# A change to a kernel

A Trainium2 kernel in Tile. Each change is traced through the code before it is run; then its result is given, and at the end why.

## The inputs

From the reference program:

~~~python
kernel_name = 'mk_gnn_resnorm_d1_gnn_r8_658456'
_drawn_inputs = setup_inputs
def setup_inputs(seed: int=0):
    np.random.seed(seed)
    _w = jnp.asarray
    def _rec_inputs():
        import jax
        import jax.numpy as jnp
        _gk = jax.random.key(seed)
        x = -0.0005121 + 1.001 * jax.random.normal(jax.random.fold_in(_gk, 1), (12500, 64), jnp.float32)
        src = jax.random.randint(jax.random.fold_in(_gk, 2), (400000,), 0, 12500, jnp.int32)
        dst = jnp.minimum((12500 * jax.random.uniform(jax.random.fold_in(_gk, 3), (400000,)) ** 2.0).astype(jnp.int32), 99999)
        _o = jnp.argsort(dst, stable=True)
        src = src[_o]
        dst = dst[_o]
        edge_attr_64 = -9.77346e-05 + 0.999888 * jax.random.normal(jax.random.fold_in(_gk, 12), (400000, 64), jnp.float32)
        return (x, src, dst, edge_attr_64)
    x, src, dst, edge_attr_64 = _rec_inputs()
    def _L0_gnn_setup():
        import jax, jax.numpy as jnp
        import numpy as np
        N_NODES = 6250
        N_EDGES = 100000
        NDIM_IN = 64
        EDIM = 64
        NDIM_OUT = 64
        key = jax.random.key(seed)
        ks = jax.random.split(key, 8)
        def xav(k, shape):
            fan_in, fan_out = (shape[0], shape[-1])
            std = np.sqrt(2.0) * np.sqrt(2.0 / (fan_in + fan_out))
            return jax.random.normal(k, shape, dtype=jnp.float32) * std
        return {'nfeats': jax.random.normal(ks[0], (N_NODES, NDIM_IN), dtype=jnp.float32), 'efeats': jax.random.normal(ks[1], (N_EDGES, EDIM), dtype=jnp.float32), 'W_ne': xav(ks[2], (NDIM_IN + EDIM, NDIM_OUT)), 'W_attn': xav(ks[3], (2 * NDIM_IN + EDIM, 1)), 'b_attn': jnp.zeros((1,), dtype=jnp.float32), 'W_out': xav(ks[4], (NDIM_IN + NDIM_OUT, NDIM_OUT)), 'src': jax.random.randint(ks[5], (N_EDGES,), 0, N_NODES, dtype=jnp.int64 if jax.config.jax_enable_x64 else jnp.int32), 'dst': jax.random.randint(ks[6], (N_EDGES,), 0, N_NODES, dtype=jnp.int64 if jax.config.jax_enable_x64 else jnp.int32)}
    _L0_gnn_all = _L0_gnn_setup()
    _L0_gnn_in = {k: v for k, v in _L0_gnn_all.items() if k in ('W_ne', 'W_attn', 'b_attn', 'W_out')}
    del _L0_gnn_all
    return {'x': x, 'src': src, 'dst': dst, 'edge_attr_64': edge_attr_64, 'L0_gnn_W_ne': _L0_gnn_in['W_ne'], 'L0_gnn_W_attn': _L0_gnn_in['W_attn'], 'L0_gnn_b_attn': _L0_gnn_in['b_attn'], 'L0_gnn_W_out': _L0_gnn_in['W_out']}
def setup_inputs(seed=0):
    import zlib
    import numpy as np
    out = dict(_drawn_inputs(seed))
    spreads = {}
    factors = {}
    for name, (base, spread) in spreads.items():
        noise = np.random.default_rng([zlib.crc32(name.encode()), seed]).standard_normal(out[name].shape)
        drawn = base * np.exp(spread * noise) if base else spread * noise
        out[name] = jnp.asarray(drawn.astype(out[name].dtype))
    for name, factor in factors.items():
        out[name] = (out[name] * factor).astype(out[name].dtype)
    return out
~~~

## The kernel

This version passes the check below. Parts that the changes do not touch are left out, as marked.

~~~python
from contextlib import ExitStack, nullcontext
import concourse.bass as bass
import concourse.tile as tile
from concourse import mybir
from concourse.bass import ds
from concourse.masks import make_identity
from concourse._compat import with_exitstack
F32 = mybir.dt.float32
I32 = mybir.dt.int32
AF = mybir.ActivationFunctionType
OP = mybir.AluOpType
AX = mybir.AxisListType
P = 128
T = 4
GE = P * T
# ... lines 16 to 21 left out
S = 48
BG = 32
SG = 4
BS = 16
HQ = 4
EW = 65
ZB = 8
HB = 5
RING = 3072
NBC = 4
LATE = 8.0
NOW = 2
BF16 = mybir.dt.bfloat16
EngineType = mybir.EngineType
def sorted_path(ctx, tc, x, dst, idx, edge, w_ne, w_attn, b_attn, w_out, out, flag):
    nc = tc.nc
    N, D = x.shape
    E = edge.shape[0]
    NB = (N + P - 1) // P
    NFULL = N // P
    TAIL = N - NFULL * P
    NG = idx.shape[0]
    REST = E - (NG - 1) * GE
    RP = REST // T
    assert REST == P and NG % BG
    within = "a destination is a node"
    const = ctx.enter_context(tc.tile_pool(name="const", bufs=1))
    dram = ctx.enter_context(tc.tile_pool(name="dram", bufs=1, space=bass.MemoryType.DRAM))
    ident = const.tile([P, P], F32, name="ident")
# ... lines 51 to 57 stand in the diff
        sizes.insert(0, min(left, BS))
        left -= sizes[0]
    starts = [sum(sizes[:k]) for k in range(len(sizes))]
    def width(g):
        q = min(1.0, (g + 1) / NG)
        return min(S, int(42 * q + 7) // 4 * 4)
    widths = [width(b0 + G) for b0, G in zip(starts, sizes)]
    eps_col = const.tile([P, 1], F32, name="eps_col")
    nc.vector.memset(eps_col, EPS)
    d3s = [const.tile([P, P + 2], I32, name=f"edges_of{i}") for i in range(2)]
    mrows = [const.tile([1, 2, P + 2], F32, name=f"tops{i}") for i in range(2)]
    srows = [const.tile([1, 2, P + 2], F32, name=f"dens{i}") for i in range(2)]
    for i in range(2):
        nc.vector.memset(d3s[i], N)
# ... lines 72 to 75 left out
    wout = const.tile([D, 2, D], F32, name="wout")
    slots0 = const.tile([P, S], F32, name="slots0")
    nc.gpsimd.iota(slots0, pattern=[[1, S]], base=0, channel_multiplier=0,
                   allow_small_or_imprecise_dtypes=True)
    acc = const.tile([P, RING + S], F32, name="acc")
    xall = const.tile([P, NB, EW], F32, name="xall")
    table = dram.tile([NB * P, EW], F32, name="table")
    SD = (NB * P + 2 * S - 1) // S * S
    sdflat = dram.tile([SD], F32, name="sdflat")
    wins = [dram.tile([P, S], F32, name=f"wins{k}") for k in range((NG + P - 1) // P)]
    d0i = const.tile([1, NG], I32, name="d0i")
    lates = const.tile([P, len(sizes)], F32, name="lates")
    d0b = const.tile([P, NG], F32, name="d0b")
    fars = const.tile([P, len(sizes)], F32, name="fars")
    ups = const.tile([P, len(sizes)], F32, name="ups")
    earlies = const.tile([P, len(sizes)], F32, name="earlies")
    both = const.tile([P, D], F32, name="both")
    scrap_row = const.tile([1, 1], F32, name="scrap_row")
    loop = ExitStack()
    chunks = loop.enter_context(tc.tile_pool(name="chunks", bufs=2))
    feats = loop.enter_context(tc.tile_pool(name="feats", bufs=ZB))
    tiny = loop.enter_context(tc.tile_pool(name="tiny", bufs=2))
    psum = loop.enter_context(tc.tile_pool(name="psum", bufs=2, space=bass.MemoryType.PSUM))
    def cut(bank, *widths):
        at, out_ = 0, []
        for w in widths:
            out_.append(bank[:, at:at + w])
            at += w
        assert at <= 512
        return out_
    fixed = psum.tile([P, 512], F32, name="fixed", bufs=1)
    slots, w_edge, alpha, win, ysum, scrap = cut(fixed, S, D, T * BG, SG * S, SG * T, 8)
    w_edge = w_edge.unsqueeze(1)
    alpha0 = alpha
    alpha = alpha.rearrange("p (t g) -> p t g", t=T)
    win = win.rearrange("p (g s) -> p g s", g=SG)
    ysum = ysum.rearrange("p (g t) -> p g t", g=SG)
    soft = psum.tile([P, 512], F32, name="soft", bufs=1)
    yraw, ev, scan1, scan2 = cut(soft, T * BG, P, P, P)
    yraw = yraw.rearrange("p (t g) -> p t g", t=T)
    lines = psum.tile([P, 512], F32, name="lines", bufs=1)
    ends, ini, farp, w_src = cut(lines, 2 * P, 4, P + 1, D)
    ends = ends[0:1].rearrange("o (k i) -> o k i", k=2)
    pps = psum.tile([P, 512], F32, name="pps", bufs=1)
    pp, pens, w_dst = cut(pps, T * BS, 2 * P, D)
    pp = pp.rearrange("p (t g) -> p t g", t=T)
    pens = pens[0:1].rearrange("o (k i) -> o k i", k=2)
    def listed(k):
        g0, G = starts[k], sizes[k]
        srcs = chunks.tile([P, BS, 2 * T], I32, name="srcs", bufs=3)
        last = g0 + G == NG
        if last:
            nc.vector.memset(srcs, 0)
            nc.sync.dma_start(out=srcs[0:RP, G - 1], in_=idx[NG - 1, P - RP:P])
        for a in range(0, G - last, SG if k == 0 else G):
            b = min(a + (SG if k == 0 else G), G - last)
            nc.sync.dma_start(out=srcs[:, a:b], in_=idx[g0 + a:g0 + b].rearrange("g p c -> p g c"))
        return srcs
    def as_floats(k, srcs):
        G = sizes[k]
        nc.scalar.activation(pp[:, :, 0:G], srcs[:, 0:G, T:2 * T].rearrange("p g t -> p t g"), AF.Copy)
    def slots_of(k):
        g0, G = starts[k], sizes[k]
        drel = chunks.tile([P, T, BG], F32, name="drel", bufs=3)
        nc.vector.tensor_tensor(drel[:, :, 0:G], pp[:, :, 0:G],
                                d0b[:, g0:g0 + G].unsqueeze(1).to_broadcast([P, T, G]), op=OP.subtract)
        if g0 + G == NG:
            nc.vector.memset(drel[RP:2 * RP, :, G - 1:G], -1.0)
            nc.vector.memset(drel[2 * RP:P, :, G - 1:G], -1.0)
        nc.vector.tensor_reduce(fars[:, k:k + 1], drel[:, :, 0:G], axis=AX.XY, op=OP.max)
        nc.vector.tensor_scalar(fars[:, k:k + 1], fars[:, k:k + 1], 1.0 - widths[k], None, op0=OP.add)
        return drel
    def edges(g0, n):
        ze = feats.tile([P, SG, T, D], F32, name="ze", bufs=3)
        whole = min(n, NG - 1 - g0)
        if whole:
# ... lines 152 to 158 stand in the diff
    def gather(g0, n, srcs, b0, plain):
# ... lines 160 to 168 stand in the diff
    fetched, early = {}, {}
    def ahead_of(g0, n, b0):
        Sk = widths[starts.index(b0)]
        ze = early.pop(g0) if g0 in early else edges(g0, n)
        wrow = tiny.tile([P, SG, S], F32, name="wrow")[:, :, 0:Sk]
        for k in range(g0 // P, (g0 + n - 1) // P + 1):
            a, b1 = max(g0, k * P), min(g0 + n, (k + 1) * P)
            by = nc.sync if b0 else nc.scalar
# ... lines 177 to 208 stand in the diff
    def to_line(line, col):
        nc.tensor.transpose(in_order(line), col, ident)
    def to_col(col, line):
        nc.tensor.transpose(col, line, ident[0:1, 0:1])
    def turned(table_):
        line = tiny.tile([1, 2, P], F32, name="line")
        nc.scalar.activation(line.rearrange("o k (h g) -> o k h g", h=HQ),
                             table_[:, :, 0:P].rearrange("o k (g h) -> o k h g", h=HQ), AF.Copy)
        for i in range(2):
            to_col(ini[:, i:i + 1], line[:, i, :])
    def neighbours(k):
        g0, G = starts[k], sizes[k]
        d3 = d3s[k % 2]
        last = g0 + G == NG
        if k and G < BS:
            nc.vector.memset(d3, N)
        n = G - 1 if last else G
        for h in range(HQ):
            r0 = 0
            if g0 == 0 and h == 0:
                nc.vector.memset(d3[0:1, 0:1], -1)
                nc.sync.dma_start(out=d3[0:1, 1:P + 2], in_=dst[0:P + 1].unsqueeze(0))
                r0 = 1
            if n > r0:
                at = dst[(g0 + r0) * GE + h * P - 1:(g0 + r0) * GE + h * P]
                nc.sync.dma_start(out=d3[h * BG + r0:h * BG + n, :],
                                  in_=bass.AP(at.tensor, at.offset, [[GE, n - r0], [1, P + 2]]))
        if last:
            nc.sync.dma_start(out=d3[n:n + 1, 0:P + 1], in_=dst[E - P - 1:E].unsqueeze(0))
    def between(k):
        d3 = d3s[k % 2]
        far = rows.tile([P, P + 2], F32, name="far")
        nc.scalar.activation(far, d3, AF.Copy, scale=FAR)
        nc.scalar.activation(farp, d3[:, 0:P + 1], AF.Copy, scale=FAR)
        nfar = tiny.tile([P, 1], F32, name="nfar")
        nc.scalar.activation(nfar, d3[:, P + 1:P + 2], AF.Copy, scale=-FAR)
        step = rows.tile([P, P + 1], F32, name="step", bufs=2)
        nc.vector.tensor_tensor_reduce(step, farp, far[:, 1:P + 2], 1.0, -3e38, OP.subtract, OP.max, ups[:, k:k + 1])
# ... lines 247 to 257 left out
    def lines_of(step, same, pen, mask):
        rw = tiny.tile([1, 4, P], F32, name="rw")
        nc.scalar.activation(rw[:, 0:2, :], pens, AF.Copy)
        nc.scalar.activation(rw[:, 2:4, :], pens, AF.Relu, bias=1.0)
        return step, same, pen, mask, rw
    def softmax(k, about, carry, fill):
        G = sizes[k]
        first = k == 0
        R = HQ * G
# ... lines 267 to 278 left out
        nc.vector.transpose(er.rearrange("r t q -> r (t q)"), yraw.rearrange("p t g -> p (t g)"))
        ev3 = ev.rearrange("r (q t) -> r q t", t=T)
        nc.scalar.activation(ev3, er.rearrange("r t q -> r q t"), AF.Copy)
        nc.vector.scalar_tensor_tensor(ev3, er.rearrange("r t q -> r q t"), SLOPE, ev3, op0=OP.mult, op1=OP.max)
# ... lines 283 to 285 left out
        nc.scalar.activation(bnd, scan2[:, 0:P:P - 1], AF.Copy)
# ... lines 287 to 300 left out
        if not first:
            over = tiny.tile([1, 2], F32, name="over")
            nc.vector.tensor_scalar(over[:, 0:1], rtm[:, 0:1], top[:, 0:1], 0.0, op0=OP.subtract, op1=OP.max)
            nc.scalar.activation(over[:, 1:2], over[:, 0:1], AF.Exp, scale=-1.0)
            nc.scalar.activation(den[:, 0:1], carry[1], AF.Copy, scale=over[:, 1:2])
        nc.vector.tensor_tensor_scan(scan1, same[:, 0:P], ev, 0.0, OP.mult, OP.add)
        nc.vector.tensor_tensor_scan(scan2[:, ::-1], same[:, 1:P + 1][:, ::-1], scan1[:, ::-1], 0.0, OP.mult, OP.max)
        bnd = rows.tile([P, 2], F32, name="bnd")
        nc.scalar.activation(bnd, scan2[:, 0:P:P - 1], AF.Copy)
# ... lines 310 to 312 left out
        nc.vector.tensor_tensor_scan(rts[:, 0:R][:, ::-1], rw[:, 3, 0:R][:, ::-1], ends[:, 1, 0:R][:, ::-1],
                                     0.0, OP.mult, OP.add)
        nc.vector.tensor_tensor_scan(den[:, 1:P + 1], rw[:, 2, :], ends[:, 0, :], den[:, 0:1] if not first else 0.0, OP.mult, OP.add)
        turned(srow)
        fill()
        nc.vector.scalar_tensor_tensor(scan1, mask[:, 1, :], ini[:, 1:2], scan2, op0=OP.mult, op1=OP.add)
        nc.vector.scalar_tensor_tensor(scan2, mask[:, 0, :], ini[:, 0:1], scan1, op0=OP.mult, op1=OP.add)
# ... lines 320 to 322 left out
        nc.vector.tensor_tensor(al.rearrange("r t q -> r q t"), ev.rearrange("r (q t) -> r q t", t=T),
                                share.rearrange("r (q t) -> r q t", t=T), op=OP.mult)
        nc.vector.transpose(alpha0, al.rearrange("r t q -> r (t q)"))
        fac = None
        if not first:
            both_ = scrap[0:1, 0:1]
            nc.vector.tensor_scalar(both_, rts[:, 0:1], den[:, 0:1], None, op0=OP.add)
            part = tiny.tile([1, 1], F32, name="part")
            nc.vector.reciprocal(part, both_)
            keep = tiny.tile([1, 1], F32, name="keep")
            nc.scalar.activation(keep, part, AF.Copy, scale=den[:, 0:1])
            to_col(ini[:, 2:3], keep.to_broadcast([1, P]))
            fac = ini[:, 2:3]
        return fac, (top[:, R:R + 1], den[:, R:R + 1])
# ... lines 337 to 351 stand in the diff
                    nc.tensor.matmul(pg[:, g, :], zx[:, g, t, 1:EW + D], w[:, g, t, :],
# ... lines 353 to 359 stand in the diff
        _, vs = nc.values_load_multi_w_load_instructions(
            d0i[0:1, g0:g0 + n], engines=(EngineType.DVE,), min_val=0, max_val=RING - 1,
            skip_runtime_bounds_check_because=within)
        for g in range(n):
            if g == 0 and fac is not None:
                a1 = acc[:, ds(vs[0], 1)]
                nc.vector.tensor_scalar(a1, a1, fac, None, op0=OP.mult)
            ag = acc[:, ds(vs[g], Sk)]
            nc.vector.tensor_tensor(ag, ag, pg[:, g, :], op=OP.add)
    CB = 7
    before = ExitStack()
    pre = before.enter_context(tc.tile_pool(name="pre", bufs=2))
    attn = pre.tile([P, 3 * D], F32, name="attn", bufs=1)
    nc.scalar.dma_start(out=attn, in_=w_attn.rearrange("k o -> o k").to_broadcast([P, 3 * D]))
    nc.scalar.dma_start(out=b_col, in_=b_attn.unsqueeze(0).to_broadcast([P, 1]))
    nc.scalar.dma_start(out=wne, in_=w_ne)
    nc.scalar.dma_start(out=wout, in_=w_out.rearrange("(h k) o -> k h o", h=2))
    lists = {0: listed(0)}
    xts = []
    for c0 in range(0, NB, CB):
        c1 = min(c0 + CB, NB)
        f1 = min(c1, NFULL)
        xt = xall[:, c0:c1, :]
        if c1 > NFULL:
            nc.vector.memset(xt[:, NFULL - c0:NB - c0, :], 0.0)
            nc.sync.dma_start(out=xt[0:TAIL, NFULL - c0, 1:EW], in_=x[NFULL * P:N, :])
        if f1 > c0:
            nc.sync.dma_start(
                out=xt[:, 0:f1 - c0, 1:EW],
                in_=x[c0 * P:f1 * P, :].rearrange("(b p) f -> p b f", p=P))
        xts.append(xt)
# ... lines 391 to 395 left out
    wks = [const.tile([P, S], F32, name=f"wk{k}") for k in range(NW)]
    nc.scalar.activation(w_dst, attn[:, D:2 * D], AF.Copy)
    nc.scalar.activation(w_src, attn[:, 0:D], AF.Copy)
    nc.scalar.activation(fixed[:, 0:S], slots0, AF.Copy)
    nc.scalar.activation(fixed[:, S:S + D], attn[:, 2 * D:3 * D], AF.Copy)
    nc.vector.memset(yraw, 0.0)
    with before:
        def window(k):
            nc.gpsimd.indirect_dma_start(
                out=wks[k], out_offset=None, in_=sdflat.rearrange("(r s) -> r s", s=S),
                in_offset=bass.IndirectOffsetOnAxis(ap=d0p[:, k:k + 1], axis=1))
        def dots(c0, c1, by, to):
            prod = pre.tile([P, 2 * CB, D], F32, name="prod")
            n = c1 - c0
            nc.vector.tensor_tensor(prod[:, :n, :], xall[:, c0:c1, 1:EW],
                                    by.unsqueeze(1).to_broadcast([P, n, D]), op=OP.mult)
            nc.vector.tensor_reduce(to, prod[:, :n, :], axis=AX.X, op=OP.add)
# ... lines 413 to 415 left out
        nc.scalar.dma_start(out=sdflat[NB * P:SD].unsqueeze(0), in_=zero)
        nc.sync.dma_start(out=d0p[:, 0:NW - 1], in_=dst[0:(NW - 1) * P * GE].rearrange("(k p e) -> p k e", p=P, e=GE)[:, :, 0])
        nc.sync.dma_start(out=d0p[0:NG - (NW - 1) * P, NW - 1:NW],
                          in_=dst[(NW - 1) * P * GE:E].rearrange("(e o) -> e o", o=1)[0:E - (NW - 1) * P * GE:GE, :])
        with tc.manual_schedule(engines={EngineType.DVE, EngineType.Pool, EngineType.Activation, EngineType.PE, EngineType.SP}):
            lots0 = [(g0, min(SG, sizes[0] - g0)) for g0 in range(0, sizes[0], SG)]
# ... lines 422 to 425 left out
            psd = psum.tile([P, SG, P], F32, name="pg", bufs=4)[0:NB, 0, :]
            nc.tensor.transpose(psd, sd, ident)
# ... lines 428 to 439 left out
            d0f = pre.tile([1, NG], F32, name="d0f", bufs=1)
            nc.vector.tensor_copy(d0f, d0i)
            for g0 in range(0, NG, 3 * P):
                n = min(3 * P, NG - g0)
                pb = psum.tile([P, SG, P], F32, name="pg", bufs=4).rearrange("p k n -> p (k n)")
                nc.tensor.matmul(pb[:, :n], ones_row, d0f[:, g0:g0 + n], start=True, stop=True)
                nc.scalar.activation(d0b[:, g0:g0 + n], pb[:, :n], AF.Copy)
            turns_ = pre.tile([1, NG], F32, name="turns_", bufs=1)
            for r in range(RING, N, RING):
                nc.vector.tensor_scalar(turns_, d0f, float(RING), -float(RING), op0=OP.is_ge, op1=OP.mult)
                nc.vector.tensor_tensor(d0i if r + RING >= N else d0f, turns_, d0f, op=OP.add)
            window(0)
            ahead += [gather(g0, n, lists[0], 0, True) for g0, n in lots0[-1:]]
            for k in range(1, NW):
                window(k)
        last_of_front = nc.vector.memset(scrap_row, 0.0).ins
    work = loop.enter_context(tc.tile_pool(name="work", bufs=2))
    rows = loop.enter_context(tc.tile_pool(name="rows", bufs=1))
    with tc.issue_after(last_of_front):
        nc.vector.memset(acc, 0.0)
    pwt = psum.tile([P, SG, P], F32, name="pg", bufs=4)
    nc.tensor.transpose(pwt[0:D, 0, :], wne, ident)
    wt = work.tile([D, NBC, P], F32, name="xtt", bufs=3)
# ... lines 463 to 468 stand in the diff
            nc.tensor.transpose(pxt[0:D, j, :], xall[:, c0 + j, 1:EW], ident)
        return c0, pxt
    def finish1(c0, pxt):
        n = min(NBC, NB - c0)
# ... lines 473 to 484 stand in the diff
            nc.tensor.matmul(po[:, j, :], acc[:, a0 + j * P:a0 + (j + 1) * P], both, start=False, stop=True)
        cleaned.append(c0 + n)
        return c0, po
    def finish3(c0, po, more=True):
        n = min(NBC, NB - c0)
        nf = min(n, NFULL - c0)
        a0 = c0 * P % RING
        if c0 * P + RING < N:
            nc.vector.memset(acc[:, a0:a0 + n * P], 0.0)
        nc.vector.scalar_tensor_tensor(po, po, 0.0, xall[:, c0:c0 + n, 1:EW], op0=OP.max, op1=OP.add)
        mean = tiny.tile([P, NBC], F32, name="mean")[:, 0:n]
        nc.vector.tensor_reduce(mean, po, axis=AX.X, op=OP.add)
        nc.vector.scalar_tensor_tensor(po, mean.unsqueeze(2).to_broadcast([P, n, D]), -1.0 / D, po, op0=OP.mult, op1=OP.add)
        sq = work.tile([P, NBC, D], F32, name="sq", bufs=2)
        nc.scalar.activation(sq[:, 0:n, :], po, AF.Square)
        var = tiny.tile([P, NBC], F32, name="var")[:, 0:n]
        nc.vector.tensor_reduce(var, sq[:, 0:n, :], axis=AX.X, op=OP.add)
        nc.scalar.activation(var, var, AF.Sqrt, scale=1.0 / D, bias=eps_col)
        if more:
            nc.scalar.activation(scrap_row[:, 0:1], ones_row[:, 0:1], AF.Exp)
        nc.vector.reciprocal(var, var)
        yo = work.tile([P, NBC, D], F32, name="yo", bufs=2)
        nc.vector.tensor_tensor(yo[:, 0:n, :], po, var.unsqueeze(2).to_broadcast([P, n, D]), op=OP.mult)
        if nf:
# ... lines 509 to 515 stand in the diff
    for c0 in range(0, NB, NBC):
        share = min(1.0, (c0 + NBC) * P / N) ** 0.5
        need = E * share + LATE * (E * share * (1.0 - share)) ** 0.5 + GE / 4
        while k + 1 < len(sizes) and starts[k + 1] * GE < need:
            k += 1
        due[k].append(c0)
    nc.vector.memset(earlies, 0.0)
    with loop:
        carry = None
        done = []
        lots = [[(g0, min(SG, b0 + G - g0)) for g0 in range(b0, b0 + G, SG)] for b0, G in zip(starts, sizes)]
        for k, parts in enumerate(ENDS, len(sizes) - len(ENDS)):
            lots[k] = [(starts[k] + sum(parts[:i]), n) for i, n in enumerate(parts)]
        flat = [(g0, n, b0) for b0, lot in zip(starts, lots) for g0, n in lot]
        follows = {flat[i][0]: flat[i + 1] for i in range(len(flat) - 1)}
        sums = []
        def add_up(most=SG * BG):
            while sums and most:
                g0, n, pg, b0, fac = sums.pop(0)
                add_in(g0, n, pg, b0, fac)
                most -= 1
# ... lines 537 to 545 stand in the diff
                k, g0, n, zx, w, b0, g, pg = later[0]
                pg = bank(k) if pg is None else pg
                upto = min(n, g + SG // 2)
                products(k, pg, zx, w, range(g, upto))
                later[0][6:] = [upto, pg]
                if upto == n:
                    later.pop(0)
                    behind.append((g0, n, pg, b0, None))
        def meanwhile():
            add_up(1)
            some_products()
        with tc.manual_schedule(engines={EngineType.PE, EngineType.DVE, EngineType.Activation, EngineType.SP}):
            ready = {}
            for k in range(2):
                as_floats(k, lists[k])
                ready[k] = slots_of(k)
            about = between(0)
            at_ends(*about)
            nc.scalar.dma_start(out=wins[0], in_=wks[0])
            ahead_of(*flat[0])
# ... lines 566 to 571 stand in the diff
                    lists[k + 2] = listed(k + 2)
                if k + 1 < len(sizes):
                    neighbours(k + 1)
                tiles = [ahead.pop(0) if ahead else gather(g0, n, srcs, b0, k == 0) for g0, n in lots[k]]
                parts = []
                after = None
                for i, (g0, n) in enumerate(lots[k]):
                    if g0 in follows:
                        ahead_of(*follows[g0])
                    if k == 0 and i == len(lots[k]) - 1:
                        for j in range(1, NW):
                            m = min(P, NG - j * P)
                            nc.sync.dma_start(out=wins[j][0:m, :], in_=wks[j][0:m])
                    hot = scores(g0, n, tiles[i], drel, b0, k == 0)
                    parts.append((g0, n, tiles[i], hot))
                    if i == 0:
# ... lines 588 to 594 stand in the diff
                            after = between(k + 1)
# ... lines 596 to 606 stand in the diff
                    at_ends(*about)
# ... lines 608 to 620 stand in the diff
                    else:
# ... lines 622 to 650 stand in the diff
    E = edge.shape[0]
    NB = (N + P - 1) // P
    NFULL = N // P
    TAIL = N - NFULL * P
    NG = idx.shape[0]
    NSLOT = U + LOOK
    RW = D + 2
    AW = D + RW
    const = ctx.enter_context(tc.tile_pool(name="const", bufs=1))
    dram = ctx.enter_context(tc.tile_pool(name="dram", bufs=1, space=bass.MemoryType.DRAM))
    ident = const.tile([P, P], F32, name="ident")
    make_identity(nc, ident)
    attn = const.tile([P, 3 * D], F32, name="attn")
    nc.sync.dma_start(out=attn, in_=w_attn.rearrange("k o -> o k").to_broadcast([P, 3 * D]))
    b_col = const.tile([P, 1], F32, name="b_col")
    nc.sync.dma_start(out=b_col, in_=b_attn.unsqueeze(0).to_broadcast([P, 1]))
# ... lines 667 to 669 left out
    wout = const.tile([D, 2, D], F32, name="wout")
    nc.scalar.dma_start(out=wout, in_=w_out.rearrange("(h k) o -> k h o", h=2))
    w_edge = attn[:, 2 * D:3 * D].unsqueeze(1)
    part = const.tile([P, 1], F32, name="part")
    nc.gpsimd.iota(part, pattern=[[0, 1]], base=0, channel_multiplier=1,
# ... lines 675 to 679 left out
    nc.vector.tensor_scalar(negslot, part, -FAR, None, op0=OP.mult)
    blk_col = const.tile([P, 1], F32, name="blk_col")
    nc.vector.tensor_scalar(blk_col, part, -float(NB), None, op0=OP.add)
    acc = const.tile([P, NB + 1, AW], F32, name="acc")
    nc.gpsimd.memset(acc, 0.0)
# ... lines 685 to 689 left out
    nc.vector.memset(xt[:, NFULL:NB, :], 0.0)
    nc.vector.memset(xt[:, :, D + 1:D + 2], 1.0)
    CB = 14
    with tc.tile_pool(name="pre", bufs=2) as pre:
        for c0 in range(0, NB, CB):
            c1 = min(c0 + CB, NB)
            f1 = min(c1, NFULL)
# ... lines 697 to 701 left out
            if c1 > NFULL:
                nc.sync.dma_start(out=xt[0:TAIL, NFULL, 0:D], in_=x[NFULL * P:N, :])
            for k, to in ((0, xt[:, c0:c1, D]), (1, st[:, c0:c1, 0])):
                prod = pre.tile([P, CB, D], F32, name="prod")
                nc.vector.tensor_tensor(
                    prod[:, :n, :], xt[:, c0:c1, 0:D],
                    attn[:, k * D:(k + 1) * D].unsqueeze(1).to_broadcast([P, n, D]), op=OP.mult)
                nc.vector.tensor_reduce(to, prod[:, :n, :], axis=AX.X, op=OP.add)
# ... lines 710 to 720 left out
    with tc.tile_pool(name="rng", bufs=1) as rng, \
            tc.tile_pool(name="rngp", bufs=1, space=bass.MemoryType.PSUM) as rngp:
# ... lines 723 to 737 left out
        for op, to in ((OP.min, gmin), (OP.max, gmax)):
# ... lines 739 to 747 left out
        nc.vector.tensor_scalar(lo, part, float(P), None, op0=OP.mult)
# ... lines 749 to 761 left out
        nc.vector.tensor_reduce(last, mark, axis=AX.XY, op=OP.max)
        nc.vector.tensor_scalar(gno, gno, -1.0, float(NG + 1), op0=OP.mult, op1=OP.add)
        nc.vector.tensor_tensor(mark, met, gno, op=OP.mult)
        nc.vector.tensor_reduce(nfirst, mark, axis=AX.XY, op=OP.max)
# ... lines 766 to 789 left out
    work = ctx.enter_context(tc.tile_pool(name="work", bufs=2))
    tiny = ctx.enter_context(tc.tile_pool(name="tiny", bufs=4))
# ... lines 792 to 831 left out
        nc.vector.tensor_reduce(s, prod, axis=AX.X, op=OP.add)
# ... lines 833 to 858 left out
    def weights(psum, pd, low):
        w = work.tile([P, T, P], F32, name="w")
        nc.vector.tensor_tensor(w, pd, low, op=OP.max)
        pw = psum.tile([P, T, P], F32, name="pw")
        for t in range(T):
            nc.tensor.transpose(pw[:, t, :], w[:, t, :], ident)
        wt = work.tile([P, T, P], F32, name="wt")
        nc.scalar.activation(wt, pw, AF.Copy)
        return wt
    def sums(psum, i, b, corr, wt):
        pg = psum.tile([P, AW], F32, name="pg", bufs=1)
# ... lines 870 to 874 left out
        nc.vector.scalar_tensor_tensor(ab, ab, corr, pg, op0=OP.mult, op1=OP.add)
    with tc.tile_pool(name="psum", bufs=2, space=bass.MemoryType.PSUM) as psum:
# ... lines 877 to 904 left out
    with tc.tile_pool(name="fin", bufs=2) as fin, \
            tc.tile_pool(name="finp", bufs=2, space=bass.MemoryType.PSUM) as finp:
        NBC = 4
        for c0 in range(0, NB, NBC):
# ... lines 909 to 923 left out
            xtt = fin.tile([D, NBC, P], F32, name="xtt")
# ... lines 925 to 929 left out
            po = finp.tile([P, NBC, D], F32, name="po")
# ... lines 931 to 972 left out
):
    nc = tc.nc
    mark = ctx.enter_context(tc.tile_pool(name="mark", bufs=1))
    flag = mark.tile([1, 1], I32, name="flag")
# ... lines 977 to 983 left out
def _groups(src, dst):
# ... lines 985 to 989 left out
    parts = [np.concatenate([rows(src), rows(dst)], axis=2)]
# ... lines 991 to 994 left out
    return np.ascontiguousarray(np.concatenate(parts, axis=0))
def kernel(x, src, dst, edge_attr_64, L0_gnn_W_ne, L0_gnn_W_attn, L0_gnn_b_attn, L0_gnn_W_out):
# ... lines 997 to 1012 left out
    for name, a in arrays.items():
        a = np.ascontiguousarray(a)
        maps[f"in_{name}_dram"] = a
        args.append(nc.dram_tensor(f"in_{name}_dram", a.shape, mybir.dt.from_np(a.dtype),
                                   kind="ExternalInput").ap())
    args.append(nc.dram_tensor("out_0_dram", arrays["x"].shape, F32, kind="ExternalOutput").ap())
# ... lines 1019 to 1022 left out
~~~

## The check

Each version is built for the chip and then run in the instruction-level simulator with its race detector on. The run must end, and the outputs must be finite and agree with the reference within bounds. A version can fail by a data race, a semaphore race, a deadlock, NaN or inf, wrong values, a read of memory that it has not written, or a refusal by the build. The simulator fills memory that was never written with NaN and refuses most reads of bytes that still belong to an earlier tile. Tile gives a tile its slot at its first write; tiles of one tag take their slots in the order in which the code first writes them, while other ready work may be reordered; a deadlock over slots is found when the kernel is built.

## Change 1, to the kernel above

~~~diff
--- before.py
+++ after.py
@@ -51,7 +51,9 @@
     make_identity(nc, ident)
     ones_row = const.tile([1, P], F32, name="ones_row")
     nc.vector.memset(ones_row, 1.0)
-    ENDS = ((3, 3, 3, 3), (3, 3, 2, 2), (3, 2, 2, 1))
+    ones_col = const.tile([P, 1], F32, name="ones_col")
+    nc.vector.memset(ones_col, 1.0)
+    ENDS = ((3, 3, 3, 3), (3, 3, 3, 3), (2, 2, 1, 1))
     sizes = [sum(parts) for parts in ENDS]
     left = NG - sum(sizes)
     while left > 0:
@@ -152,7 +154,6 @@
             nc.sync.dma_start(out=ze[:, 0:whole].rearrange("p g t f -> p g (t f)"),
                               in_=edge[g0 * GE:(g0 + whole) * GE, :].rearrange("(g p t) f -> p g (t f)", g=whole, t=T))
         if whole < n:
-            nc.vector.memset(ze[:, n - 1], 0.0)
             nc.sync.dma_start(out=ze[0:RP, n - 1],
                               in_=edge[E - REST:E, :].rearrange("(p t) f -> p t f", t=T))
         return ze
@@ -160,9 +161,10 @@
         zx = feats.tile([P, SG, T, EW + D], F32, name="zx")
         for g in range(n):
             for t in range(T):
-                at = srcs[:, g0 + g - b0, t:t + 1]
+                r = RP if g0 + g == NG - 1 else P
+                at = srcs[0:r, g0 + g - b0, t:t + 1]
                 nc.gpsimd.indirect_dma_start(
-                    out=zx[:, g, t, 1:EW] if plain else zx[:, g, t, 0:EW], out_offset=None,
+                    out=zx[0:r, g, t, 1:EW] if plain else zx[0:r, g, t, 0:EW], out_offset=None,
                     in_=x[:, :] if plain else table[:, :],
                     in_offset=bass.IndirectOffsetOnAxis(ap=at, axis=0))
         return zx
@@ -177,32 +179,36 @@
             by.dma_start(out=wrow[:, a - g0:b1 - g0, :],
                               in_=wins[k][a - k * P:b1 - k * P, 0:Sk].unsqueeze(0).to_broadcast([P, b1 - a, Sk]))
         fetched[g0] = ze, wrow
+    def rows_of(g0, n):
+        assert g0 + n < NG or n == 1
+        return RP if g0 + n == NG else P
     def scores(g0, n, zx, drel, b0, plain):
         b = g0 - b0
+        r = rows_of(g0, n)
         Sk = widths[starts.index(b0)]
         ze, wrow = fetched.pop(g0)
-        nc.scalar.activation(win[:, 0:n, 0:Sk], wrow[:, 0:n, :], AF.Copy)
-        nc.scalar.activation(zx[:, 0:n, :, EW:EW + D], ze[:, 0:n], AF.Copy)
+        nc.scalar.activation(win[0:r, 0:n, 0:Sk], wrow[0:r, 0:n, :], AF.Copy)
+        nc.scalar.activation(zx[0:r, 0:n, :, EW:EW + D], ze[0:r, 0:n], AF.Copy)
         pr = feats.tile([P, SG, T, D], F32, name="pr", bufs=1)
-        nc.vector.tensor_tensor(pr[:, 0:n], ze[:, 0:n],
-                                w_edge.unsqueeze(1).to_broadcast([P, n, T, D]), op=OP.mult)
-        nc.vector.tensor_reduce(ysum[:, 0:n], pr[:, 0:n], axis=AX.X, op=OP.add)
+        nc.vector.tensor_tensor(pr[0:r, 0:n], ze[0:r, 0:n],
+                                w_edge[0:r].unsqueeze(1).to_broadcast([r, n, T, D]), op=OP.mult)
+        nc.vector.tensor_reduce(ysum[0:r, 0:n], pr[0:r, 0:n], axis=AX.X, op=OP.add)
         if plain:
             nc.vector.tensor_tensor(pr[:, 0:n], zx[:, 0:n, :, 1:EW],
                                     w_src.unsqueeze(1).unsqueeze(1).to_broadcast([P, n, T, D]), op=OP.mult)
             nc.vector.tensor_reduce(zx[:, 0:n, :, 0], pr[:, 0:n], axis=AX.X, op=OP.add)
-        nc.vector.tensor_tensor(ysum[:, 0:n], ysum[:, 0:n], zx[:, 0:n, :, 0], op=OP.add)
+        nc.vector.tensor_tensor(ysum[0:r, 0:n], ysum[0:r, 0:n], zx[0:r, 0:n, :, 0], op=OP.add)
         hot = work.tile([P, SG, T, S], BF16, name="hot", bufs=HB)[:, :, :, 0:Sk]
         nc.vector.tensor_tensor(
-            hot[:, 0:n], slots[:, 0:Sk].unsqueeze(1).unsqueeze(1).to_broadcast([P, n, T, Sk]),
-            drel[:, :, b:b + n].rearrange("p t g -> p g t").unsqueeze(3).to_broadcast([P, n, T, Sk]),
+            hot[0:r, 0:n], slots[0:r, 0:Sk].unsqueeze(1).unsqueeze(1).to_broadcast([r, n, T, Sk]),
+            drel[0:r, :, b:b + n].rearrange("p t g -> p g t").unsqueeze(3).to_broadcast([r, n, T, Sk]),
             op=OP.is_equal)
         at = pr[:, :, :, 0:Sk]
-        nc.vector.tensor_tensor(at[:, 0:n], hot[:, 0:n],
-                                win[:, 0:n, 0:Sk].unsqueeze(2).to_broadcast([P, n, T, Sk]), op=OP.mult)
+        nc.vector.tensor_tensor(at[0:r, 0:n], hot[0:r, 0:n],
+                                win[0:r, 0:n, 0:Sk].unsqueeze(2).to_broadcast([r, n, T, Sk]), op=OP.mult)
         sdst = tiny.tile([P, SG, T], F32, name="sdst")
-        nc.vector.tensor_reduce(sdst[:, 0:n], at[:, 0:n], axis=AX.X, op=OP.add)
-        nc.vector.tensor_tensor(yraw[:, :, b:b + n].rearrange("p t g -> p g t"), ysum[:, 0:n], sdst[:, 0:n], op=OP.add)
+        nc.vector.tensor_reduce(sdst[0:r, 0:n], at[0:r, 0:n], axis=AX.X, op=OP.add)
+        nc.vector.tensor_tensor(yraw[0:r, :, b:b + n].rearrange("p t g -> p g t"), ysum[0:r, 0:n], sdst[0:r, 0:n], op=OP.add)
         return hot
     def in_order(row):
         return row.rearrange("o (g h) -> o h g", h=HQ)
@@ -337,15 +343,16 @@
     def weights(g0, n, hot, b0):
         b = g0 - b0
         Sk = widths[starts.index(b0)]
+        r = rows_of(g0, n)
         w = work.tile([P, SG, T, S], F32, name="w", bufs=4)[:, :, :, 0:Sk]
         nc.vector.tensor_tensor(
-            w[:, 0:n], hot[:, 0:n],
-            alpha[:, :, b:b + n].rearrange("p t g -> p g t").unsqueeze(3).to_broadcast([P, n, T, Sk]),
+            w[0:r, 0:n], hot[0:r, 0:n],
+            alpha[0:r, :, b:b + n].rearrange("p t g -> p g t").unsqueeze(3).to_broadcast([r, n, T, Sk]),
             op=OP.mult)
         return w
     def bank(k):
         return psum.tile([P, SG, P], F32, name="pg", bufs=4)[:, :, 0:widths[k]]
-    def products(k, pg, zx, w, groups):
+    def products(k, pg, zx, w, groups, r=P):
         for g in groups:
             for t in range(T):
                 if k + 2 < len(sizes):
@@ -353,7 +360,7 @@
                                      start=(t == 0), stop=(t == T - 1))
                 else:
                     for at in (0, D):
-                        nc.tensor.matmul(pg[at:at + D, g, :], zx[:, g, t, 1 + at:1 + at + D], w[:, g, t, :],
+                        nc.tensor.matmul(pg[at:at + D, g, :], zx[0:r, g, t, 1 + at:1 + at + D], w[0:r, g, t, :],
                                          start=(t == 0), stop=(t == T - 1))
     def add_in(g0, n, pg, b0, fac):
         Sk = widths[starts.index(b0)]
@@ -463,6 +470,22 @@
     nc.vector.tensor_copy(wt[:, 0, :], pwt[0:D, 0, :])
     nc.tensor.matmul(pwt[:, 1, 0:D], wt[:, 0, :], wout[:, 1, :], start=True, stop=True)
     nc.vector.tensor_copy(both, pwt[:, 1, 0:D])
+    def late_of(k):
+        nc.vector.tensor_scalar(lates[:, k:k + 1], d0b[:, starts[k] + sizes[k] - 1:starts[k] + sizes[k]],
+                                float(S - RING - cleaned[-1] * P), None, op0=OP.add)
+    def raised():
+        worst = tiny.tile([P, 4], F32, name="worst")
+        bad = tiny.tile([P, 4], F32, name="bad")
+        for i, (col, op) in enumerate(((fars, OP.max), (ups, OP.max), (lates, OP.max), (earlies, OP.min))):
+            nc.vector.tensor_reduce(worst[:, i:i + 1], col, axis=AX.X, op=op)
+        nc.vector.tensor_scalar(bad[:, 0:3], worst[:, 0:3], 0.0, None, op0=OP.is_gt)
+        nc.vector.tensor_scalar(bad[:, 3:4], worst[:, 3:4], 0.0, None, op0=OP.is_lt)
+        pbad = psum.tile([P, SG, P], F32, name="pg", bufs=4)[0:1, 0, 0:4]
+        nc.tensor.matmul(pbad, ones_col, bad, start=True, stop=True)
+        some = tiny.tile([1, 1], F32, name="some")
+        nc.vector.tensor_reduce(some, pbad, axis=AX.X, op=OP.max)
+        nc.vector.tensor_scalar(some, some, 1.0, None, op0=OP.min)
+        nc.vector.tensor_copy(flag, some)
     def finish0(c0):
         pxt = psum.tile([P, NBC, P], F32, name="pg", bufs=4)
         for j in range(min(NBC, NB - c0)):
@@ -473,12 +496,27 @@
         xtt = work.tile([D, NBC, P], F32, name="xtt", bufs=3)
         nc.scalar.activation(xtt[:, 0:n, :], pxt[0:D, 0:n, :], AF.Copy)
         return c0, xtt
+    def unwrap(c0):
+        if c0 and c0 * P % RING == 0:
+            nc.vector.tensor_tensor(acc[:, 0:S], acc[:, 0:S], acc[:, RING:RING + S], op=OP.add)
+            if c0 * P + RING < N:
+                nc.vector.memset(acc[:, RING:RING + S], 0.0)
+    def front(c0, xtt, po, opens):
+        for j in range(min(NBC, NB - c0)):
+            nc.tensor.matmul(po[:, j, :], xtt[:, j, :], wout[:, 0, :], start=opens and j == 0, stop=False,
+                             skip_group_check=True)
+        return c0, po
+    def behind_front(c0, po):
+        a0 = c0 * P % RING
+        unwrap(c0)
+        for j in range(min(NBC, NB - c0)):
+            nc.tensor.matmul(po[:, j, :], acc[:, a0 + j * P:a0 + (j + 1) * P], both, start=False, stop=True,
+                             skip_group_check=True)
+        return c0, po
     def finish2(c0, xtt):
         n = min(NBC, NB - c0)
         a0 = c0 * P % RING
-        if a0 == 0 and c0:
-            nc.vector.tensor_tensor(acc[:, 0:S], acc[:, 0:S], acc[:, RING:RING + S], op=OP.add)
-            nc.vector.memset(acc[:, RING:RING + S], 0.0)
+        unwrap(c0)
         po = psum.tile([P, NBC, P], F32, name="pg", bufs=4)[:, 0:n, 0:D]
         for j in range(n):
             nc.tensor.matmul(po[:, j, :], xtt[:, j, :], wout[:, 0, :], start=True, stop=False)
@@ -509,7 +547,7 @@
             nc.sync.dma_start(out=out[c0 * P:(c0 + nf) * P, :].rearrange("(b p) f -> p b f", p=P),
                               in_=yo[:, 0:nf, :])
         if n > nf:
-            nc.sync.dma_start(out=out[NFULL * P:N, :], in_=yo[0:TAIL, n - 1, :])
+            nc.scalar.dma_start(out=out[NFULL * P:N, :], in_=yo[0:TAIL, n - 1, :])
     cleaned = [0]
     due = [[] for _ in sizes]
     k = 0
@@ -537,9 +575,6 @@
                 k = starts.index(b0)
                 if g0 + n == b0 + sizes[k]:
                     done.extend(due[k])
-                    if due[k] and k + 1 < len(sizes):
-                        nc.vector.tensor_scalar(earlies[:, k:k + 1], d0b[:, starts[k + 1]:starts[k + 1] + 1],
-                                                -float((due[k][-1] + NBC) * P), None, op0=OP.add)
         later, behind = [], []
         def some_products():
             if later:
@@ -566,6 +601,7 @@
             turned_x, ready_x, open_ = finish0(0), None, None
             for k, G in enumerate(sizes):
                 b0 = starts[k]
+                final = k + 1 == len(sizes)
                 srcs, drel = lists.pop(k), ready.pop(k)
                 more = k + 2 < len(sizes)
                 if more:
@@ -588,7 +624,10 @@
                         about = lines_of(*about)
                         if turned_x:
                             ready_x, turned_x = finish1(*turned_x), None
-                    if i == 1:
+                        if due[k] and not final:
+                            nc.vector.tensor_scalar(earlies[:, k:k + 1], d0b[:, starts[k + 1]:starts[k + 1] + 1],
+                                                    -float((due[k][-1] + NBC) * P), None, op0=OP.add)
+                    if i == (0 if final else 1):
                         if more:
                             as_floats(k + 2, lists[k + 2])
                         if k + 1 < len(sizes):
@@ -596,11 +635,28 @@
                         if open_:
                             finish3(*open_)
                             open_ = None
+                    if final and i == 1:
+                        late_of(k)
+                        raised()
+                        fronts = [front(*ready_x, pps[:, T * BS:T * BS + NBC * D].rearrange("p (j d) -> p j d", d=D), True)]
+                        c0 = ready_x[0] + NBC
+                        assert NB - NBC // 2 <= c0 < NB
+                        x1 = finish1(*finish0(c0))
+                        fronts.append(front(*x1, pps[:, T * BS + 2 * P + D:512].rearrange("p (j d) -> p j d", d=D), False))
                 fac, carry = softmax(k, about, carry, meanwhile)
                 while later:
                     some_products()
+                if final:
+                    nc.scalar.activation(scrap_row[:, 0:1], ones_row[:, 0:1], AF.Sqrt)
+                    lasts = [(g0, n, zx, weights(g0, n, hot, b0)) for g0, n, zx, hot in parts]
                 sums.extend(behind)
                 behind.clear()
+                if final:
+                    for i, (g0, n, zx, w) in enumerate(lasts):
+                        pg = bank(k)
+                        products(k, pg, zx, w, range(n), rows_of(g0, n))
+                        sums.append((g0, n, pg, b0, fac if i == 0 else None))
+                    break
                 add_up()
                 if after:
                     about = after
@@ -608,13 +664,12 @@
                 if done and ready_x:
                     assert done.pop(0) == ready_x[0]
                     open_, ready_x = finish2(*ready_x), None
-                if not ready_x and k + 1 < len(sizes) and cleaned[-1] < NB:
+                if not ready_x and cleaned[-1] < NB:
                     turned_x = finish0(cleaned[-1])
-                nc.vector.tensor_scalar(lates[:, k:k + 1], d0b[:, b0 + G - 1:b0 + G],
-                                        float(S - RING - cleaned[-1] * P), None, op0=OP.add)
+                late_of(k)
                 for i, (g0, n, zx, hot) in enumerate(parts):
                     w = weights(g0, n, hot, b0)
-                    if i < NOW or k + 1 == len(sizes):
+                    if i < NOW:
                         pg = bank(k)
                         products(k, pg, zx, w, range(n))
                         sums.append((g0, n, pg, b0, fac if i == 0 else None))
@@ -622,29 +677,12 @@
                         later.append([k, g0, n, zx, w, b0, 0, None])
                 if more:
                     ready[k + 2] = slots_of(k + 2)
-            if open_:
-                finish3(*open_)
             add_up()
-        bad = tiny.tile([P, 4], F32, name="bad")
-        worst = tiny.tile([P, 4], F32, name="worst")
-        nc.vector.tensor_reduce(worst[:, 0:1], fars, axis=AX.X, op=OP.max)
-        nc.vector.tensor_reduce(worst[:, 3:4], lates, axis=AX.X, op=OP.max)
-        nc.vector.tensor_reduce(worst[:, 1:2], ups, axis=AX.X, op=OP.max)
-        nc.vector.tensor_reduce(worst[:, 2:3], earlies, axis=AX.X, op=OP.min)
-        nc.vector.tensor_scalar(bad[:, 0:1], worst[:, 0:1], 0.0, None, op0=OP.is_gt)
-        nc.vector.tensor_scalar(bad[:, 3:4], worst[:, 3:4], 0.0, None, op0=OP.is_gt)
-        nc.vector.tensor_scalar(bad[:, 1:2], worst[:, 1:2], 0.0, None, op0=OP.is_gt)
-        nc.vector.tensor_scalar(bad[:, 2:3], worst[:, 2:3], 0.0, None, op0=OP.is_lt)
-        pbad = psum.tile([P, SG, P], F32, name="pg", bufs=4)[0:1, 0:4]
-        for k in range(4):
-            nc.tensor.matmul(pbad[:, k, :], bad[:, k:k + 1], ident, start=True, stop=True)
-        some = tiny.tile([1, 1], F32, name="some")
-        nc.vector.tensor_reduce(some, pbad, axis=AX.XY, op=OP.max)
-        nc.vector.tensor_copy(flag, some)
-        for c0 in done:
-            if not ready_x or ready_x[0] != c0:
-                ready_x = finish1(*finish0(c0))
-            finish3(*finish2(*ready_x), more=False)
+            assert done == [c0 for c0, _ in fronts] and open_ is None
+            for part in fronts:
+                behind_front(*part)
+        for part in fronts:
+            finish3(*part, more=False)
 def general_path(ctx, tc, x, dst, idx, edge, w_ne, w_attn, b_attn, w_out, out):
     nc = tc.nc
     N, D = x.shape
~~~

### Trace

1. Hunks in order.
- `ones_col` [P,1] added. `ENDS` becomes batches of 12, 12, 6, so `sizes`, `starts`, `due` shift.
- `edges`: the memset of `ze[:, n - 1]` is removed.
- `gather`: the last group fills rows 0:RP of `zx` only.
- `rows_of` added. `scores` works on rows 0:r of `win`, `ysum`, `yraw` (PSUM) and `zx`, `pr`, `hot`, `sdst` (SBUF).
- `weights` and the split branch of `products` use rows 0:r.
- New `late_of` and `raised` (tags `worst`, `bad`, `some`, `pg`).
- New `unwrap`, `front`, `behind_front`, with `skip_group_check=True`.
- The tail store moves to `nc.scalar`.
- The `earlies` write moves from `add_up` to lot 0 of batch k.
- Final batch: `finish3(*open_)` at lot 0; `late_of`, `raised` and two fronts in bank `pps` at lot 1; then Sqrt, `lasts`, products, `break`.
- The old flag block and finish loop give way to `behind_front` and `finish3` on `fronts`.

2. Numbers. N = 12500, NB = 98, NFULL = 97, TAIL = 84. E = 400000 = 781·512 + 128, so NG = 782, REST = 128, RP = 32. `left` = 782 − 30 = 752 = 47·16, giving 50 batches. Starts: batch 46 at 736, 47 at 752, 48 at 764, 49 at 776. The final lots are (776,2), (778,2), (780,1), (781,1). `rows_of(781, 1)` gives 32 with n == 1, and lot (780,1) gives 781 < 782. The assert holds.

3. Does anything read rows 32:128 of the last group? `ze`, `zx`, `hot`, `pr`, `sdst` and `w` are all written and read on 0:32. Batch 49 fails `k + 2 < len(sizes)`, so the split matmuls with `zx[0:r, ...]` and `w[0:r, ...]` run, K = 32 from partition 0. `plain` is true only for k = 0, where r = P. Column 5 of `yraw`, rows 32:128, keeps batch 48's finite scores, and `yraw` was set by `nc.vector.memset(yraw, 0.0)`. Those entries belong to rows where `d3` holds N. Every cut read has a matching write.

4. `due` near the end. c0 = 88: share = √(11776/12500) = 0.9706, need ≈ 388243 + 855 + 128 = 389226. starts[48]·512 = 391168 is above that and starts[47]·512 = 385024 below, so k = 47. c0 = 92: share 0.99148, need ≈ 396593 + 465 + 128 = 397186, below starts[49]·512 = 397312, so k = 48. c0 = 96: need 400128, k = 49. c0 = 84: need ≈ 380934 against starts[47]·512 = 385024, so k = 46.

5. When does `done` fill? Lots at or past `NOW` go to `later`, reach `sums` after the next batch's softmax, and are added by the `add_up()` that follows. So `due[k]` enters `done` in trip k+1.
- Trip 47: `finish2(84)`, `cleaned[-1]` = 88, `finish0(88)`.
- Trip 48: `finish1(88)` at lot 0, `finish3(84)` at lot 1, later `finish2(88)`, `finish0(92)`.
- Trip 49: lot 0 makes `ready_x` = 92 and runs `finish3(88)`. At lot 1 c0 = 96, and 96 ≤ 96 < 98 holds.
After the `break`, `add_up()` extends `done` with 92, then 96, which equals the fronts' list, and `open_` is None. Both asserts are met.

6. Do the new `earlies` or the `widths` raise the flag? `earlies[48]` is d0b[776] − 12288. The expected dst at edge 397312 is 12500·(0.99328)² ≈ 12332, a margin of 44 nodes against a spread of about 3. Widths of the last batches are min(48, 49//4·4) = 48, and a group spans about 32 nodes. `lates[49]` ≈ 12492 + 48 − 3072 − 92·128 < 0. `raised` reads all 50 columns: `fars[49]` comes from `slots_of(49)` in trip 47, `ups[49]` from `between(49)` in trip 48, `lates[49]` from the `late_of(k)` just above, `earlies` from its memset. `pbad` sums 0/1 values over partitions and `OP.min` with 1.0 clamps. The flag stays 0.

7. Layout of `pps`: `pp` 0:64, `pens` 64:320, `w_dst` 320:384, 384:512 uncut. Front 92 writes 64:320 as [P,4,64]; front 96 writes 384:512 as [P,2,64]. Is `pens` still live? Its reads for batch 49 are in `lines_of` at lot 0, copied to `rw`, before lot 1. `at_ends` is left out, but with `if k + 1 < len(sizes)` false no `between` runs, and the `break` precedes the call. `pp` was last read in trip 47. The region is free.

8. Accumulation bits. The Trainium skill, PSUM — Partial Sum Buffer, states that a first matmul clears the bits of the whole bank on the quadrants it writes, and that a later matmul without the flag overwrites where the bit is clear and adds where it is set. It also gives the idiom of one flag per bank with disjoint columns. Here j = 0 of front 92 has `start=True` with M = 128, clearing all four quadrants. The five other `front` matmuls overwrite disjoint columns and set their bits. `behind_front` then adds. Does another flagged PE write hit `pps` in between? The printed softmax transposes go to `ini` in bank `lines`; the rest use `pg`. Lines 267 to 300 are partly left out. Could front 96 issue before the clearing matmul? The fronts lie inside `tc.manual_schedule` with PE, and matmuls complete in program order by the same page.

9. `unwrap`. For c0 = 96, 12288 % 3072 = 0, so the overflow is added to `acc[:, 0:S]`; 12288 + 3072 ≥ N skips the memset, and nothing reads `acc[:, RING:RING + S]` afterwards. c0 = 72 gives 12288 < 12500 and still clears. `behind_front(92)` reads `acc[:, 2560:3072]` after the last `add_up()`. Block 0 of the ring was cleared by `finish3(72)`.

10. Slots of `pg`, four buffers, trip 49. Live on entry: batch 48's two `NOW` banks (unread until `add_up`), `po` of 88, `pxt` of 92. Lot 0 frees `pxt` through ACT and `po` through `finish3`. Lot 1 takes `pbad` and `pxt` of 96, both released within the lot. During softmax `meanwhile` frees one old bank per call and takes at most one per two calls; `while later` ends with at most four live. The final products need four more, released by `add_in` calls written after the `break`. On DVE, batch 48's `add_in` calls come first and need only products already issued, so each PE wait is met without a cycle.

11. Slots of `w`, four buffers. `lasts` writes four `w` tiles on DVE before any `add_in`. They need batch 48's deferred products done, which are all issued earlier on PE, by the end of `while later`. Those need `pg` slots: with no `meanwhile` call at all, two old plus two new still fit in four. `hot` holds four of five, `xtt` two of three.

12. Order of rescaling. `fac` scales `acc` at group 776's first node, and batch 48's sums precede it in `sums` because `sums.extend(behind)` runs first. `ini[:, 2:3]` of batch 48 is used by the first `meanwhile`, before softmax rewrites it.

13. `finish3` on `pps`: DVE and ACT touch one bank, which Tile serialises. For c0 = 96, n = 2 and `po` is [P,2,64], matching `xall[:, 96:98, 1:EW]`. The added Sqrt reads 1.0 and writes `scrap_row`. The scalar tail DMA is a plain copy from `yo[0:84, 1, :]`.

14. No fault was met in the printed lines. The riskiest new access is the accumulation of six column groups in `pps`, closed by `start=opens and j == 0` with disjoint columns. Next come the slot pressure on `pg` and the left-out softmax lines. The version should pass.

Verdict before the run: it passes the check (chance of passing: 77 in 100).

### Result

The version passed the check. It also gave the right result on a Trainium2 chip.

## Why change 1 passed

A near version read memory that it had not written, or went out of bounds:

~~~text
RuntimeError: Attempt to read data for sbuf tensor zx_24088 (id: 2589) accessed memory that's potentially conflicting with
  - zx_23242 (line 162, id: 2484)
~~~

From that version to this one (the hunks that bear on the fault; 4 others are left out):

~~~diff
--- before.py
+++ after.py
@@ -181,30 +180,34 @@
                               in_=wins[k][a - k * P:b1 - k * P, 0:Sk].unsqueeze(0).to_broadcast([P, b1 - a, Sk]))
         fetched[g0] = ze, wrow
+    def rows_of(g0, n):
+        assert g0 + n < NG or n == 1
+        return RP if g0 + n == NG else P
     def scores(g0, n, zx, drel, b0, plain):
         b = g0 - b0
+        r = rows_of(g0, n)
         Sk = widths[starts.index(b0)]
         ze, wrow = fetched.pop(g0)
-        nc.scalar.activation(win[:, 0:n, 0:Sk], wrow[:, 0:n, :], AF.Copy)
-        nc.scalar.activation(zx[:, 0:n, :, EW:EW + D], ze[:, 0:n], AF.Copy)
+        nc.scalar.activation(win[0:r, 0:n, 0:Sk], wrow[0:r, 0:n, :], AF.Copy)
+        nc.scalar.activation(zx[0:r, 0:n, :, EW:EW + D], ze[0:r, 0:n], AF.Copy)
         pr = feats.tile([P, SG, T, D], F32, name="pr", bufs=1)
-        nc.vector.tensor_tensor(pr[:, 0:n], ze[:, 0:n],
-                                w_edge.unsqueeze(1).to_broadcast([P, n, T, D]), op=OP.mult)
-        nc.vector.tensor_reduce(ysum[:, 0:n], pr[:, 0:n], axis=AX.X, op=OP.add)
+        nc.vector.tensor_tensor(pr[0:r, 0:n], ze[0:r, 0:n],
+                                w_edge[0:r].unsqueeze(1).to_broadcast([r, n, T, D]), op=OP.mult)
+        nc.vector.tensor_reduce(ysum[0:r, 0:n], pr[0:r, 0:n], axis=AX.X, op=OP.add)
         if plain:
             nc.vector.tensor_tensor(pr[:, 0:n], zx[:, 0:n, :, 1:EW],
                                     w_src.unsqueeze(1).unsqueeze(1).to_broadcast([P, n, T, D]), op=OP.mult)
             nc.vector.tensor_reduce(zx[:, 0:n, :, 0], pr[:, 0:n], axis=AX.X, op=OP.add)
-        nc.vector.tensor_tensor(ysum[:, 0:n], ysum[:, 0:n], zx[:, 0:n, :, 0], op=OP.add)
+        nc.vector.tensor_tensor(ysum[0:r, 0:n], ysum[0:r, 0:n], zx[0:r, 0:n, :, 0], op=OP.add)
         hot = work.tile([P, SG, T, S], BF16, name="hot", bufs=HB)[:, :, :, 0:Sk]
         nc.vector.tensor_tensor(
-            hot[:, 0:n], slots[:, 0:Sk].unsqueeze(1).unsqueeze(1).to_broadcast([P, n, T, Sk]),
-            drel[:, :, b:b + n].rearrange("p t g -> p g t").unsqueeze(3).to_broadcast([P, n, T, Sk]),
+            hot[0:r, 0:n], slots[0:r, 0:Sk].unsqueeze(1).unsqueeze(1).to_broadcast([r, n, T, Sk]),
+            drel[0:r, :, b:b + n].rearrange("p t g -> p g t").unsqueeze(3).to_broadcast([r, n, T, Sk]),
             op=OP.is_equal)
         at = pr[:, :, :, 0:Sk]
-        nc.vector.tensor_tensor(at[:, 0:n], hot[:, 0:n],
-                                win[:, 0:n, 0:Sk].unsqueeze(2).to_broadcast([P, n, T, Sk]), op=OP.mult)
+        nc.vector.tensor_tensor(at[0:r, 0:n], hot[0:r, 0:n],
+                                win[0:r, 0:n, 0:Sk].unsqueeze(2).to_broadcast([r, n, T, Sk]), op=OP.mult)
         sdst = tiny.tile([P, SG, T], F32, name="sdst")
-        nc.vector.tensor_reduce(sdst[:, 0:n], at[:, 0:n], axis=AX.X, op=OP.add)
-        nc.vector.tensor_tensor(yraw[:, :, b:b + n].rearrange("p t g -> p g t"), ysum[:, 0:n], sdst[:, 0:n], op=OP.add)
+        nc.vector.tensor_reduce(sdst[0:r, 0:n], at[0:r, 0:n], axis=AX.X, op=OP.add)
+        nc.vector.tensor_tensor(yraw[0:r, :, b:b + n].rearrange("p t g -> p g t"), ysum[0:r, 0:n], sdst[0:r, 0:n], op=OP.add)
         return hot
     def in_order(row):
@@ -341,13 +344,14 @@
         b = g0 - b0
         Sk = widths[starts.index(b0)]
+        r = rows_of(g0, n)
         w = work.tile([P, SG, T, S], F32, name="w", bufs=4)[:, :, :, 0:Sk]
         nc.vector.tensor_tensor(
-            w[:, 0:n], hot[:, 0:n],
-            alpha[:, :, b:b + n].rearrange("p t g -> p g t").unsqueeze(3).to_broadcast([P, n, T, Sk]),
+            w[0:r, 0:n], hot[0:r, 0:n],
+            alpha[0:r, :, b:b + n].rearrange("p t g -> p g t").unsqueeze(3).to_broadcast([r, n, T, Sk]),
             op=OP.mult)
         return w
     def bank(k):
         return psum.tile([P, SG, P], F32, name="pg", bufs=4)[:, :, 0:widths[k]]
-    def products(k, pg, zx, w, groups):
+    def products(k, pg, zx, w, groups, r=P):
         for g in groups:
             for t in range(T):
@@ -357,5 +361,5 @@
                 else:
                     for at in (0, D):
-                        nc.tensor.matmul(pg[at:at + D, g, :], zx[:, g, t, 1 + at:1 + at + D], w[:, g, t, :],
+                        nc.tensor.matmul(pg[at:at + D, g, :], zx[0:r, g, t, 1 + at:1 + at + D], w[0:r, g, t, :],
                                          start=(t == 0), stop=(t == T - 1))
     def add_in(g0, n, pg, b0, fac):
@@ -646,5 +655,5 @@
                     for i, (g0, n, zx, w) in enumerate(lasts):
                         pg = bank(k)
-                        products(k, pg, zx, w, range(n))
+                        products(k, pg, zx, w, range(n), rows_of(g0, n))
                         sums.append((g0, n, pg, b0, fac if i == 0 else None))
                     break
~~~

The easiest place to break was the short last group. E = 781·512 + 128 leaves 128 edges, so RP = 32. The changed `gather` sets `r = RP if g0 + g == NG - 1 else P` and writes only `zx[0:r, g, t, 0:EW]`. Rows 32:128 of that `zx` slot keep an earlier tile's bytes.

The deciding rule shows in the message: most reads of bytes still owned by an earlier tile are refused, here `zx_24088` against `zx_23242`, both of tag `zx`. The near version read `zx[:, 0:n, :, 0]` in `scores` and `zx[:, g, t, 1 + at:1 + at + D]` in `products` on all 128 rows. The message names no instruction; the add in `scores` is likely first, since the matmuls depend on it. Both reads stand in the original kernel, where `gather` filled all 128 rows, with indices from `nc.vector.memset(srcs, 0)`.

This version is kept right by `rows_of`, which returns 32 for lot (781,1). `ENDS` ends in `1, 1`, so that group stands alone, and `zx[0:r, 0:n, :, 0]` and `products(k, pg, zx, w, range(n), rows_of(g0, n))` stay inside the gathered rows. On a chip the stale rows would likely meet zero `hot` entries through `drel` = −1 (not run).

The trace in hindsight. Step 3 decided it: "Every cut read has a matching write", with RP = 32 from step 2. The near version's message names exactly that risk. Step 14 nevertheless ranked the `pps` accumulation as riskiest and did not list the `zx` rows.

No step that the verdict rests on is false. Two details slip. Step 4's need of 380934 for c0 = 84 comes to about 380948, and k is 46 either way. Step 11's "before any `add_in`" is too wide: the printed `fill()` runs `meanwhile`, whose `add_up(1)` puts an `add_in` of batch 48 ahead of `lasts`, as step 10 assumes.

Steps 3, 7, 8, 10 and 12 rested partly on left-out lines: the masking of stale `yraw` rows, `at_ends`, the softmax transposes and the number of `fill()` calls. Step 6 used expected margins for the drawn `dst`. The pass settles slot pressure on `pg` and `w` and both asserts; the right result on the chip supports step 8's single opening matmul in `pps`.

To carry over. When a change narrows a gather or load to fewer partitions of a pooled tile, list every later read of that tile, matmul operands included, and check that each is cut to the same rows or that the other rows are written under the same tile first.
